# A change to a kernel

A Trainium2 kernel in raw Bass. Each change is traced through the code before it is run; then its result is given, and at the end why.

## The inputs

The reference program's inputs, by name, type and shape:

~~~text
x: float32 [64, 128, 256]
adj: float32 [64, 128, 128]
L0_gnn_Wq: float32 [256, 256]
L0_gnn_bq: float32 [256]
L0_gnn_Wk: float32 [256, 256]
L0_gnn_bk: float32 [256]
L0_gnn_Wv: float32 [256, 256]
L0_gnn_bv: float32 [256]
L0_gnn_Wo: float32 [256, 256]
L0_gnn_bo: float32 [256]
L0_gnn_g1: float32 [256]
L0_gnn_b1: float32 [256]
L0_gnn_g2: float32 [256]
L0_gnn_b2: float32 [256]
L0_gnn_Wf1: float32 [256, 1024]
L0_gnn_bf1: float32 [1024]
L0_gnn_Wf2: float32 [1024, 256]
L0_gnn_bf2: float32 [256]
L1_gnn_W1: float32 [256, 256]
L1_gnn_a_src1: float32 [8, 32]
L1_gnn_a_dst1: float32 [8, 32]
L1_gnn_g1: float32 [256]
L1_gnn_b1: float32 [256]
L1_gnn_W2: float32 [256, 256]
L1_gnn_a_src2: float32 [1, 256]
L1_gnn_a_dst2: float32 [1, 256]
L1_gnn_g2: float32 [256]
L1_gnn_b2: float32 [256]
~~~

## The kernel

This version passes the check below. Parts that the changes do not touch are left out, as marked.

~~~python
from contextlib import ExitStack
import concourse.bass as bass
from concourse import mybir
F32 = mybir.dt.float32
F32R = mybir.dt.float32r
ALU = mybir.AluOpType
ACT = mybir.ActivationFunctionType
AX = mybir.AxisListType.X
P = 128
D = 256
KT = D // P
G = 4
W4 = G * P
H = 8
HD = D // H
HA = HD + 1
FF = 4 * D
FT = FF // P
LOGIT_SCALE = HD ** -0.5
LOG_3_4 = -0.2876820724517809
EXP_LIMIT = 66.0
AVW = 96
ROWS = 40
TROW = 96
def wait_for(eng, sem, value):
    if isinstance(value, int) and value <= 0:
        return
    eng.wait_ge(sem, value)
def build(nc, x, adj, wq, bq, wk, bk, wv, bv, wo, bo, g1, b1, g2, b2, wf1, bf1, wf2, bf2,
          w1, as1, ad1, lg1, lb1, w2, as2, ad2, lg2, lb2, out):
    NG = x.shape[0]
    NC = NG // G
    assert x.shape[1:] == (P, D) and NC >= 4 and NC % 2 == 0
    ctx = ExitStack()
    with ctx:
        def sb(name, shape, dt=F32):
            return ctx.enter_context(nc.sbuf_tensor(name, shape, dt))
        def sem(name):
            return ctx.enter_context(nc.semaphore(name))
        def psum(name):
            return ctx.enter_context(nc.psum_tensor(name, [P, 512], F32))
# ... lines 42 to 64 left out
        rstd = sb("rstd", [P, G])
        neg_mr = sb("neg_mr", [P, G])
        xn = sb("xn", [P, G, D])
        xh = sb("xh", [P, KT, W4], F32R)
        xl = sb("xl", [P, KT, W4], F32R)
        REGION = 52 * 1024
# ... lines 71 to 74 left out
            def alloc(name, shape, dt=F32):
                t = nc.alloc_sbuf_tensor_at(name, shape, dt, offset=at[0])
                n = 4
                for d in shape[1:]:
                    n *= d
                at[0] += (n + 31) // 32 * 32
                assert at[0] - base_of_region <= REGION, name
                return t
# ... lines 83 to 117 left out
        gt_sb = [o(f"gt{r}", [P, G, P]) for r in range(2)]
        hb = [o(f"hb{r}", [P, G * H * HA + AVW - HA]) for r in range(2)]
        bq_sb = [o(f"bqs{r}", [P, G, 24]) for r in range(2)]
        rp = [o(f"rp{r}", [ROWS, W4], F32R) for r in range(2)]
        tmx = o("tmx", [24, G])
        tms = o("tms", [ROWS, G])
        u_sb = o("u_sb", [ROWS, W4])
        rb = o("rb", [P, W4])
        pp = [o(f"pp{r}", [P, G, P]) for r in range(2)]
        atc = [o(f"atc{r}", [P, D]) for r in range(2)]
        crec = o("crec", [P, G, H])
        y_sb = [o(f"y{r}", [P, G, D]) for r in range(2)]
        F = [psum("F0"), psum("F1")]
        BK = ctx.enter_context(nc.psum_tensor("BK", [P, 6, 512], F32))
        L_ps = BK[:, 0:2, :].rearrange("p a (h n) -> p (a h) n", n=P)
        ET_ps = BK[:, 2:4, :].rearrange("p a (h n) -> p (a h) n", n=P)
        O_ps = BK[:, 4, 0:H * HA].rearrange("p (h c) -> p h c", c=HA)
        def head_out(bank, h):
            return BK[:, bank, h * HA:h * HA + AVW]
        def head_in(t, g, h):
            return t[:, (g * H + h) * HA:(g * H + h) * HA + AVW]
        WO_ps = BK[:, 5, 0:D]
        w_in = [sem("w_in_qkvo"), sem("w_in_ff"), sem("w_in_l1"), sem("w_in_small")]
        s_ident = sem("s_ident")
        setup_dve = sem("setup_dve")
        setup_pe = sem("setup_pe")
        x_in = [sem("x_in0"), sem("x_in1")]
        adj_ld = [sem("adj_ld0"), sem("adj_ld1")]
        ln_st, ln_mv, ln_ve, ln_rs, ln_xn, ln_t, ln_xh, ln_xl = (
            sem(n) for n in ("ln_st", "ln_mv", "ln_ve", "ln_rs", "ln_xn", "ln_t", "ln_xh", "ln_xl"))
        ln_mr = sem("ln_mr")
        ln_nm = sem("ln_nm")
        adj_t = sem("adj_t")
        sp_gates = sem("sp_gates")
        kd_ld = [sem("kd_ld0"), sem("kd_ld1")]
        a_et, a_ft, a_qk, a_qkev, a_v, a_vev = (sem(n) for n in ("a_et", "a_ft", "a_qk", "a_qkev", "a_v", "a_vev"))
        a_l, a_mx, a_nm, a_e, a_tt, a_pt, a_o, a_rs, a_ri, a_att, a_at, a_ah, a_al, a_wo, a_x = (
            sem(n) for n in ("a_l", "a_mx", "a_nm", "a_e", "a_tt", "a_pt", "a_o", "a_rs", "a_ri", "a_att",
                             "a_at", "a_ah", "a_al", "a_wo", "a_x"))
        b_h, b_gh, b_gl, b_o, b_x = (sem(n) for n in ("b_h", "b_gh", "b_gl", "b_o", "b_x"))
        c_gt, c_st_done, c_rows, c_rb, c_bqt, c_bq, c_h, c_hb, c_one, c_zero = (
            sem(n) for n in ("c_gt", "c_st_done", "c_rows", "c_rb", "c_bqt", "c_bq", "c_h", "c_hb", "c_one", "c_zero"))
        c_bc, c_pp, c_o, c_rec, c_att, c_x = (sem(n) for n in ("c_bc", "c_pp", "c_o", "c_rec", "c_att", "c_x"))
        d_bc, d_pp, d_o, d_rec, d_y = (sem(n) for n in ("d_bc", "d_pp", "d_o", "d_rec", "d_y"))
        y_out = [sem("y_out0"), sem("y_out1")]
        CA, CB, CC, CD = 0, NC, 2 * NC, 3 * NC
        EPS = {CA: eps_l0, CB: eps_l0, CC: eps_l1, CD: eps_l1}
        def xs(i, g):
            return x_all[:, bass.ds((i * G + g) * D, D)]
        def chunks(eng, step, n=NC):
            for i in range(2):
                step(i, 0, i)
            with eng.Fori(1, n // 2 - 1) as t:
                step(t * 2, t, 0)
                step(t * 2 + 1, t, 1)
            for i in range(n - 2, n):
                step(i, n // 2 - 1, i % 2)
# ... lines 175 to 179 left out
        def _(dve):
            def stats(c, i, g):
                dve.bn_stats(st[:, g, :], xs(i, g)).then_inc(ln_st, 1)
            def aggr(c):
                for g in range(G):
                    dve.bn_aggr(mv[:, g, :], st[:, g, :]).then_inc(ln_mv, 1)
            def normalise(c, i):
                dve.wait_ge(ln_rs, c + 1)
                wait_for(dve, ln_t, c * KT)
                for g in range(G):
                    dve.tensor_scalar(xn[:, g, :], xs(i, g), mv[:, g, 0:1], rstd[:, g:g + 1],
                                      ALU.subtract, ALU.mult).then_inc(ln_xn, 1)
            def ln_lo(c):
                for kt in range(KT):
                    dve.wait_ge(ln_xh, c * KT + kt + 1)
                    dve.tensor_tensor(xl[:, kt, :], F[kt][:], xh[:, kt, :].bitcast(F32), ALU.subtract).then_inc(ln_xl, 1)
            steps = [0]
            def done(ins):
                steps[0] += 1
                ins.then_inc(setup_dve, 1)
            def settle():
                dve.wait_ge(setup_dve, steps[0])
# ... lines 202 to 295 left out
            def a_ft_out(i, par):
                dve.wait_ge(a_et, i + 1)
                f = ft_sb[par][:].rearrange("p g n -> p (g n)")
                dve.scalar_tensor_tensor(out=f, in0=F[0][:], scalar=1.0 / 3.0, in1=f, op0=ALU.add, op1=ALU.mult).then_inc(a_ft, 1)
            def a_max(s):
                dve.wait_ge(a_l, s + 1)
                dve.tensor_reduce(mx[:], L_ps, AX, ALU.max).then_inc(a_mx, 1)
                dve.wait_ge(a_mx, s + 1)
                wait_for(dve, a_e, s)
                dve.tensor_scalar(nmx[:], mx[:], -LOGIT_SCALE, None, ALU.mult).then_inc(a_nm, 1)
            def a_norm(s):
                dve.wait_ge(a_o, s + 1)
                dve.tensor_scalar(rsum[:], O_ps[:, :, HD], 1e-6, None, ALU.max).then_inc(a_rs, 1)
                dve.wait_ge(a_rs, s + 1)
                dve.reciprocal(rinv[:], rsum[:]).then_inc(a_ri, 1)
                dve.wait_ge(a_ri, s + 1)
                wait_for(dve, a_at, s)
                dve.tensor_tensor(att[:].rearrange("p (h d) -> p h d", d=HD), O_ps[:, :, 0:HD],
                                  rinv[:].unsqueeze(2).to_broadcast([P, H, HD]), ALU.mult).then_inc(a_att, 1)
            def a_al_out(s):
                dve.wait_ge(a_ah, s + 1)
                dve.tensor_tensor(al[:], WO_ps, ah[:].bitcast(F32), ALU.subtract).then_inc(a_al, 1)
            def a_pt_out(s, par, g):
                dve.wait_ge(a_tt, s + 1)
                wait_for(dve, a_o, s)
                dve.tensor_tensor(pt_sb[:], ET_ps, ft_sb[par][:, g, :].unsqueeze(1).to_broadcast([P, H, P]), ALU.mult).then_inc(a_pt, 1)
            def a_resid(i, g, s):
                dve.wait_ge(a_wo, s + 1)
                dve.tensor_tensor(xs(i, g), WO_ps, xs(i, g), ALU.add).then_inc(a_x, 1)
            def a_ln(i, g, half, par):
                final = isinstance(i, int) and i == NC - 1
# ... lines 327 to 375 left out
            def b_step(i, half, par):
                final = isinstance(i, int) and i == NC - 1
                nxt = 0 if final else i + 1
                for f in range(FT):
                    if f == 2:
                        dve.wait_ge(ln_st, (i + CB + 2) * G)
                    dve.wait_ge(b_gh, i * FT + f + 1)
                    dve.tensor_tensor(gl[:, f, :], gf[f % 2][:], gh[:, f, :].bitcast(F32), ALU.subtract).then_inc(b_gl, 1)
                    if f == 0:
                        dve.wait_ge(*((b_x, G) if final else (a_x, (i + 2) * G)))
                    if f < 2:
                        stats(i + CB + 1, nxt, 2 * f)
                        stats(i + CB + 1, nxt, 2 * f + 1)
                    if f == 2:
                        aggr(i + CB + 1)
                    if f == 4:
                        normalise(i + CB + 1, nxt)
                if not final:
                    ln_lo(i + CB + 1)
                for g in range(G):
                    dve.wait_ge(b_o, i * G + g + 1)
                    dve.tensor_tensor(xs(i, g), BK[:, 4 + g % 2, 0:D], xs(i, g), ALU.add).then_inc(b_x, 1)
            ln_lo(CB)
            chunks(dve, b_step)
            def rows_max(e):
                dve.wait_ge(c_st_done, e + 1)
                dve.tensor_reduce(tmx[:], F[1][TROW:TROW + 24, :].rearrange("p (g n) -> p g n", n=P), AX, ALU.max).then_inc(c_rows, 1)
                dve.wait_ge(c_rows, e * 7 + 1)
                dve.tensor_scalar(tms[0:24, :], tmx[:], sgn[0:24, 0:1], None, ALU.mult).then_inc(c_rows, 1)
                dve.tensor_copy(tms[32:40, :], tmx[0:8, :]).then_inc(c_rows, 1)
            def rows_exponent(e, layer):
                dve.wait_ge(c_rows, e * 7 + 3)
                dve.scalar_tensor_tensor(out=u_sb[:].rearrange("p (g n) -> p g n", n=P),
                                         in0=F[1][0:ROWS, :].rearrange("p (g n) -> p g n", n=P), scalar=cb[layer][:, 0:1],
                                         in1=tms[:].unsqueeze(2).to_broadcast([ROWS, G, P]), op0=ALU.add, op1=ALU.add).then_inc(c_rows, 1)
                dve.wait_ge(c_rows, e * 7 + 4)
                dve.tensor_scalar(u_sb[:], u_sb[:], scl[:, 0:1], EXP_LIMIT, ALU.mult, ALU.min).then_inc(c_rows, 1)
            def rows_split(e, par):
                dve.wait_ge(c_rb, e + 1)
                dve.tensor_copy(rp[par][:], rb[0:ROWS, :]).then_inc(c_rows, 1)
                dve.wait_ge(c_rows, e * 7 + 6)
                dve.tensor_tensor(rp[par][32:40, :], rb[32:40, :], rp[par][32:40, :].bitcast(F32), ALU.subtract).then_inc(c_rows, 1)
            def hb_view(par, layer):
                if layer == 0:
                    return hb[par][:, 0:G * H * HA].rearrange("p (g h c) -> p g h c", g=G, h=H)
                return hb[par][:, 0:G * (D + 1)].rearrange("p (g h c) -> p g h c", g=G, h=1)
            def bq_out(e, par, layer):
                heads = (H, 1)[layer]
                dve.wait_ge(c_bqt, e + 1)
                dve.tensor_copy(bq_sb[par][:], F[1][:].rearrange("p (g c) -> p g c", c=P)[:, :, 0:24]).then_inc(c_bq, 1)
                dve.wait_ge(c_bq, e + 1)
                dve.tensor_copy(hb_view(par, layer)[:, :, :, D // heads], bq_sb[par][:, :, 8:8 + heads]).then_inc(c_one, 1)
            def hb_out(e, par, n):
                dve.wait_ge(c_h, e * 2 + n + 1)
                for g in range(2 * n, 2 * n + 2):
                    r = dve.tensor_tensor(hb_view(par, 0)[:, g, :, 0:HD],
                                          F[n][:, (g % 2) * D:(g % 2 + 1) * D].rearrange("p (h d) -> p h d", h=H),
                                          bq_sb[par][:, g, 8:8 + H].unsqueeze(2).to_broadcast([P, H, HD]), ALU.mult)
                r.then_inc(c_hb, 1)
            def next_stats(i, first, graphs):
                final = isinstance(i, int) and i == NC - 1
                if final and first == CD:
                    return
                if graphs[0] == 0:
                    if first == CD:
                        dve.wait_ge(c_x, (i + 2) * G)
                    else:
                        dve.wait_ge(*((c_x, G) if final else (b_x, (i + 2) * G)))
                for g in graphs:
                    stats(i + first + 1, 0 if final else i + 1, g)
            def split_and_aggr(i, par, first):
                more = not (isinstance(i, int) and i == NC - 1 and first == CD)
                if more:
                    dve.wait_ge(ln_st, (i + first + 2) * G)
                rows_split(i + (first - CC), par)
                if more:
                    aggr(i + first + 1)
            def c1_front(i, par, h):
                if h == 0:
                    ln_lo(i + CC)
                if h == 1:
                    next_stats(i, CC, (0, 1))
                if h == 2:
                    next_stats(i, CC, (2, 3))
                if h == 3:
                    rows_max(i)
                if h == 4:
                    rows_exponent(i, 0)
                if h == 5:
                    split_and_aggr(i, par, CC)
                if h == 6:
                    bq_out(i, par, 0)
                    hb_out(i, par, 0)
                if h == 7:
                    hb_out(i, par, 1)
            def c_scale(i, par, h):
                dve.wait_ge(c_bc, i * H + h + 1)
                dve.wait_ge(c_gt, i + 1)
                wait_for(dve, c_o, i * H + (h - 1))
                for g in range(G):
                    r = dve.scalar_tensor_tensor(out=pp[h % 2][:, g, :], in0=BK[:, h % 2, g * P:(g + 1) * P],
                                                 scalar=bq_sb[par][:, g, 16 + h:17 + h], in1=gt_sb[par][:, g, :],
                                                 op0=ALU.max, op1=ALU.mult)
                r.then_inc(c_pp, 1)
            def c_norm(i):
                for g in range(G):
                    o_ps = BK[:, 2 + g, 0:H * HA].rearrange("p (h c) -> p h c", c=HA)
                    dve.wait_ge(c_o, (i + 1) * H)
                    dve.reciprocal(crec[:, g, :], o_ps[:, :, HD]).then_inc(c_rec, 1)
                for g in range(G):
                    o_ps = BK[:, 2 + g, 0:H * HA].rearrange("p (h c) -> p h c", c=HA)
                    dve.wait_ge(c_rec, i * G + g + 1)
                    wait_for(dve, c_x, i * G + (g - 1))
                    dve.tensor_tensor(atc[g % 2][:].rearrange("p (h d) -> p h d", d=HD), o_ps[:, :, 0:HD],
                                      crec[:, g, :].unsqueeze(2).to_broadcast([P, H, HD]), ALU.mult).then_inc(c_att, 1)
            def c1_step(i, half, par):
                back = not (isinstance(i, int) and i == 0)
                for h in range(H):
                    if back:
                        c_scale(i - 1, 1 - par, h)
                    c1_front(i, par, h)
                if back:
                    c_norm(i - 1)
            dve.wait_ge(b_x, NG)
            dve.memset(tms[:], 0.0).then_inc(c_zero, 1)
            dve.memset(rb[:], 0.0).then_inc(c_zero, 1)
            for r in range(2):
                dve.memset(hb[r][:, G * H * HA:], 0.0).then_inc(c_zero, 1)
            dve.wait_ge(c_zero, 4)
            chunks(dve, c1_step)
# ... lines 506 to 508 left out
            def d_scale(i, par):
                dve.wait_ge(d_bc, i + 1)
                dve.wait_ge(c_gt, i + NC + 1)
                wait_for(dve, d_o, i * G)
                for g in range(G):
                    dve.scalar_tensor_tensor(out=pp[0][:, g, :], in0=BK[:, 0, g * P:(g + 1) * P],
                                             scalar=bq_sb[par][:, g, 16:17], in1=gt_sb[par][:, g, :],
                                             op0=ALU.max, op1=ALU.mult).then_inc(d_pp, 1)
            def d_norm(i, half, par, graphs):
                for g in graphs:
                    dve.wait_ge(d_o, i * G + g + 1)
                    dve.reciprocal(crec[:, g, 0:1], BK[:, 2 + g, D:D + 1]).then_inc(d_rec, 1)
                if graphs[0] == 0:
                    wait_for(dve, y_out[par], half * 16)
                for g in graphs:
                    dve.wait_ge(d_rec, i * G + g + 1)
                    dve.scalar_tensor_tensor(out=y_sb[par][:, g, :], in0=BK[:, 2 + g, 0:D], scalar=crec[:, g, 0:1],
                                             in1=xs(i, g), op0=ALU.mult, op1=ALU.add).then_inc(d_y, 1)
            def c2_step(i, half, par):
                back = not (isinstance(i, int) and i == 0)
                if back:
                    d_scale(i - 1, 1 - par)
                ln_lo(i + CD)
                next_stats(i, CD, (0, 1, 2, 3))
                rows_max(i + NC)
                rows_exponent(i + NC, 1)
                if back:
                    d_norm(i - 1, half - (1 - par), 1 - par, (0, 1))
                split_and_aggr(i, par, CD)
                if back:
                    d_norm(i - 1, half - (1 - par), 1 - par, (2, 3))
                bq_out(i + NC, par, 1)
            chunks(dve, c2_step)
            d_scale(NC - 1, 1)
            d_norm(NC - 1, NC // 2 - 1, 1, (0, 1, 2, 3))
        @block.sync
        def _(sp):
            def gate(sem, value):
                if isinstance(value, int) and value <= 0:
                    return
                sp.wait_ge(sem, value)
                sp.sem_inc(sp_gates, 1)
            def kp(w):
                return w.rearrange("(k p) n -> p k n", p=P)
            for w, name in ((wq, "wq"), (wk, "wk"), (wv, "wv"), (wo, "wo")):
                sp.dma_start(stage[name][:], kp(w)).then_inc(w_in[0], 16)
            def load_adj(i, half, par):
                sp.dma_start(adj_in[par][:], adj[bass.ds(i * G, G)].rearrange("g p n -> p g n")).then_inc(adj_ld[par], 16)
            def load_a(i, half, par):
# ... lines 558 to 561 left out
                load_adj(i, half, par)
                if isinstance(i, int) and i == 0:
                    for w, name in ((wf1, "wf1"), (wf2, "wf2")):
                        sp.dma_start(stage[name][:], kp(w)).then_inc(w_in[1], 16)
                    for w, name in ((w1, "w1"), (w2, "w2")):
                        sp.dma_start(stage[name][:], kp(w)).then_inc(w_in[2], 16)
            def spread_k(i, par):
                gate(a_qkev, i * 4 + 4)
                for g in range(G):
                    gate(a_l, i * G + (g - 1))
                    for r in range(4):
                        rows = slice(HD * r, HD * r + HD)
                        sp.dma_start(kd_sb[g % 2][rows, :, r, :], k_sb[par][rows, :, g * P:(g + 1) * P]).then_inc(kd_ld[g % 2], 16)
            def a_step(i, half, par):
                if not (isinstance(i, int) and i == NC - 1):
                    load_a(i + 1, half + par, 1 - par)
                if not (isinstance(i, int) and i == 0):
                    spread_k(i - 1, 1 - par)
# ... lines 580 to 583 left out
            for first in (CC, CD):
                def load_c(i, half, par, first=first):
                    gate(adj_t, i + (first - CB - 1))
                    load_adj(i, half, par)
                    if first == CD:
                        store(i, half, par)
                def store(i, half, par):
                    if isinstance(i, int) and i == 0:
                        return
                    gate(d_y, i * G)
                    sp.dma_start(out[bass.ds(i * G - G, G)].rearrange("g p d -> p g d"), y_sb[1 - par][:]).then_inc(y_out[1 - par], 16)
                chunks(sp, load_c)
            gate(d_y, NC * G)
            sp.dma_start(out[(NC - 1) * G:NC * G].rearrange("g p d -> p g d"), y_sb[1][:]).then_inc(y_out[1], 16)
            sp.wait_ge(y_out[0], 16 * (NC // 2))
            sp.wait_ge(y_out[1], 16 * (NC // 2))
        @block.gpsimd
        def _(pool):
            pool.memset(ident[:], 0.0).then_inc(s_ident, 1)
            pool.memset(neg_half[:], -0.5).then_inc(s_ident, 1)
            pool.memset(eps_l0[:], 1e-5).then_inc(s_ident, 1)
            pool.memset(eps_l1[:], 1e-6).then_inc(s_ident, 1)
            pool.memset(zero_g[:], 0.0).then_inc(s_ident, 1)
            pool.wait_ge(s_ident, 5)
            pool.affine_select(out=ident[:], in_=ident[:], compare_op=ALU.not_equal, fill=1.0, base=0,
                               pattern=[[-1, P]], channel_multiplier=1).then_inc(s_ident, 1)
            def rstd_of(c, eps):
                pool.wait_ge(ln_mv, c * G + G)
                pool.tensor_tensor(ve[:], mv[:, :, 1], eps[:], ALU.add).then_inc(ln_ve, 1)
                pool.wait_ge(ln_ve, c + 1)
                pool.tensor_tensor(rstd[:], ve[:], neg_half[:], ALU.pow).then_inc(ln_rs, 1)
            def neg_mean_of(c):
                pool.wait_ge(ln_rs, c + 1)
                pool.tensor_tensor(ve[:], mv[:, :, 0], rstd[:], ALU.mult).then_inc(ln_mr, 1)
                pool.wait_ge(ln_mr, c - CC)
                pool.tensor_tensor(neg_mr[:], zero_g[:], ve[:], ALU.subtract).then_inc(ln_nm, 1)
            rstd_of(0, EPS[CA])
            for first, last in ((CA, NC - 1), (CB, NC - 1), (CC, NC - 1), (CD, NC - 1)):
                def norms(i, half, par, first=first):
                    final = isinstance(i, int) and i == NC - 1
                    if not (final and first == CD):
                        if first >= CC:
                            pool.wait_ge(ln_xn, (i + first + 1) * G)
                        rstd_of(i + first + 1, EPS[first + NC] if final else EPS[first])
                        if first >= CC:
                            neg_mean_of(i + first + 1)
                    if first == CC and not (isinstance(i, int) and i == 0):
                        residual(i - 1)
                def residual(i):
                    for g in range(G):
                        pool.wait_ge(c_att, i * G + g + 1)
                        pool.tensor_tensor(xs(i, g), atc[g % 2][:], xs(i, g), ALU.add).then_inc(c_x, 1)
                chunks(pool, norms)
                if first == CC:
                    residual(NC - 1)
        @block.scalar
        def _(act):
            for vec, at in small_cols:
# ... lines 642 to 648 left out
            def ln_hi(c):
                for kt in range(KT):
                    act.wait_ge(ln_t, c * KT + kt + 1)
                    act.activation(xh[:, kt, :], F[kt][:], ACT.Copy).then_inc(ln_xh, 1)
            def a_adj(i, par):
                act.wait_ge(adj_t, i + 1)
                act.activation(ft_sb[par][:].rearrange("p g n -> p (g n)"), F[0][:], ACT.Exp,
                               bias=exp_bias[:, 0:1], scale=2.0).then_inc(a_et, 1)
            def a_qk_out(i, par, n):
                dst = (q_sb, k_sb)[n // 2][par][:, n % 2, :]
                act.wait_ge(a_qk, i * 4 + n + 1)
                act.activation(dst, F[(n + 1) % 2][:], ACT.Identity, bias=bcol[:, n:n + 1]).then_inc(a_qkev, 1)
            def a_v_out(i, par, n):
                act.wait_ge(a_v, i * 2 + n + 1)
                for e in range(2):
                    r = act.activation(v_sb[par][:, (2 * n + e) * H * HA:(2 * n + e + 1) * H * HA].rearrange("p (h c) -> p h c", c=HA)[:, :, 0:HD],
                                       F[1 - n][:, e * D:(e + 1) * D].rearrange("p (h c) -> p h c", c=HD), ACT.Copy)
                r.then_inc(a_vev, 1)
            def a_front(i, par, g):
                if g == 0:
                    a_adj(i, par)
                    a_qk_out(i, par, 0)
                if g == 1:
                    a_qk_out(i, par, 2)
                if g == 2:
                    a_v_out(i, par, 0)
            def a_front_early(i, par, g):
                if g == 0:
                    ln_hi(i + CA)
                if g == 1:
                    a_qk_out(i, par, 1)
                if g == 2:
                    a_qk_out(i, par, 3)
                if g == 3:
                    a_v_out(i, par, 1)
            def a_exps(s):
                act.wait_ge(a_nm, s + 1)
                wait_for(act, a_tt, s)
                for h in range(H):
                    r = act.activation(e_sb[:, h, :], L_ps[:, h, :], ACT.Exp, bias=nmx[:, h:h + 1], scale=LOGIT_SCALE)
                r.then_inc(a_e, 1)
            def a_ah_out(s):
                act.wait_ge(a_at, s + 1)
                act.activation(ah[:], WO_ps, ACT.Copy).then_inc(a_ah, 1)
            def a_step(i, half, par):
                for g in range(G):
# ... lines 695 to 700 left out
                    if g > 0:
                        a_front_early(i, par, g)
                    if not (first or (isinstance(s, int) and s == 0)):
                        a_ah_out(s - 1)
                    a_front(i, par, g)
# ... lines 706 to 712 left out
            def b_step(i, half, par):
                for f in range(FT):
                    act.wait_ge(b_h, i * FT + f + 1)
                    if f == 0:
                        wait_for(act, b_o, i * G)
                    wait_for(act, b_gl, i * FT + (f - 1))
                    act.activation(gf[f % 2][:], BK[:, f % 4, :], ACT.Gelu, bias=bcol[:, 6 + f:7 + f])
                    act.activation(gh[:, f, :], BK[:, f % 4, :], ACT.Gelu, bias=bcol[:, 6 + f:7 + f]).then_inc(b_gh, 1)
                if not (isinstance(i, int) and i == NC - 1):
                    ln_hi(i + CB + 1)
            ln_hi(CB)
            act.wait_ge(a_x, NG)
            chunks(act, b_step)
            def normalise(c, i):
                act.wait_ge(ln_nm, c - CC)
                act.wait_ge(ln_t, c * KT)
                for g in range(G):
                    act.activation(xn[:, g, :], xs(i, g), ACT.Identity, scale=rstd[:, g:g + 1],
                                   bias=neg_mr[:, g:g + 1]).then_inc(ln_xn, 1)
            def c_front(i, par, first):
                c = i + first
                ln_hi(c)
                act.wait_ge(adj_t, c - NC + 1)
                act.activation(gt_sb[par][:].rearrange("p g n -> p (g n)"), F[0][:], ACT.Exp).then_inc(c_gt, 1)
                act.wait_ge(c_rows, (c - CC) * 7 + 5)
                act.activation(rb[0:ROWS, :], u_sb[:], ACT.Exp).then_inc(c_rb, 1)
                final = isinstance(i, int) and i == NC - 1
                if not (final and first == CD):
                    normalise(c + 1, 0 if final else i + 1)
            def d_hb(i, par):
                e = i + NC
                act.wait_ge(c_bq, e + 1)
                for n in (1, 0):
                    act.wait_ge(c_h, e * 2 + 2 - n)
                    for g in range(2 * n, 2 * n + 2):
                        r = act.activation(hb[par][:, g * (D + 1):g * (D + 1) + D],
                                           (F[0], BK[:, 1, :])[n][:, (g % 2) * D:(g % 2 + 1) * D],
                                           ACT.Copy, scale=bq_sb[par][:, g, 8:9])
                    r.then_inc(c_hb, 1)
            act.wait_ge(c_zero, 4)
            def c1_step(i, half, par):
                c_front(i, par, CC)
            chunks(act, c1_step)
            def c2_step(i, half, par):
                c_front(i, par, CD)
                d_hb(i, par)
            chunks(act, c2_step)
        @block.tensor
        def _(pe):
            def three(dst, w_hi, w_lo, m_hi, m_lo, start, stop):
                pe.matmul(dst, w_hi, m_hi, start=start, stop=False)
                pe.matmul(dst, w_hi, m_lo, start=False, stop=False)
                return pe.matmul(dst, w_lo, m_hi, start=False, stop=stop)
            def wide(dst, name, at):
                hi, lo = whl[name]
                for kt in range(KT):
                    r = three(dst, hi[:, kt, at:at + P], lo[:, kt, at:at + P], xh[:, kt, :], xl[:, kt, :], kt == 0, kt == KT - 1)
                return r
            def tall(dst, name, g, bias, start):
                hi, lo = whl[name]
                if bias is not None:
                    pe.matmul(dst, ones33[:], row_bias[bias][:], start=start, stop=False, skip_group_check=True)
                for kt in range(KT):
                    n = slice(g * P, (g + 1) * P)
                    pe.matmul(dst, xh[:, kt, n], hi[:, kt, :], start=start and bias is None and kt == 0, stop=False, skip_group_check=True)
                    pe.matmul(dst, xl[:, kt, n], hi[:, kt, :], start=False, stop=False, skip_group_check=True)
                    r = pe.matmul(dst, xh[:, kt, n], lo[:, kt, :], start=False, stop=(kt == KT - 1), skip_group_check=True)
                return r
            def ln_turn(c):
                pe.wait_ge(ln_xn, c * G + G)
                for kt in range(KT):
                    for g in range(G):
                        r = pe.transpose(F[kt][:, g * P:(g + 1) * P], xn[:, g, kt * P:(kt + 1) * P], ident[:])
                    r.then_inc(ln_t, 1)
# ... lines 787 to 808 left out
            def a_proj(i, n):
                wait_for(pe, *(((ln_xl, (i + CA) * KT + 2)), (a_ft, i + 1), (a_qkev, i * 4 + 1), (a_qkev, i * 4 + 2))[n])
                wide(F[(n + 1) % 2][:], ("wq", "wk")[n // 2], (n % 2) * P).then_inc(a_qk, 1)
            def a_vproj(i, n):
                pe.wait_ge(a_qkev, i * 4 + 3 + n)
                for e in range(2):
                    r = tall(F[1 - n][:, e * D:(e + 1) * D], "wv", 2 * n + e, None, e == 0)
                r.then_inc(a_v, 1)
            def adj_turn(c, half, par, first):
                before = {CA: 0, CC: NC // 2, CD: NC}[first]
                pe.wait_ge(adj_ld[par], (half + 1 + before) * 16)
                pe.wait_ge(ln_xl, c * KT + 1)
                for g in range(G):
                    r = pe.transpose(F[0][:, g * P:(g + 1) * P], adj_in[par][:, g, :], ident[:])
                r.then_inc(adj_t, 1)
            def a_front_a(i, half, par, g):
                if g == 0:
                    wait_for(pe, a_vev, i * 2)
                    ln_turn(i + CA)
                if g == 1:
                    a_proj(i, 1)
                if g == 2:
                    a_proj(i, 3)
                if g == 3:
                    a_vproj(i, 1)
            def a_front_b(i, half, par, g):
                if g == 0:
                    adj_turn(i + CA, half, par, CA)
                    a_proj(i, 0)
                if g == 1:
                    a_proj(i, 2)
                if g == 2:
                    a_vproj(i, 0)
            def a_logits(s, i, par, g):
                pe.wait_ge(a_qkev, i * 4 + 4)
                wait_for(pe, a_e, s)
                pe.wait_ge(kd_ld[g % 2], (i * 2 + (g // 2 + 1)) * 64)
                for t in range(2):
                    r = pe.matmul(BK[:, t, :], q_sb[par][:, t, g * P:(g + 1) * P], kd_sb[g % 2][:, t].rearrange("p h n -> p (h n)"),
                                  start=True, stop=True)
                r.then_inc(a_l, 1)
            def a_turn(s):
                pe.wait_ge(a_e, s + 1)
                wait_for(pe, a_pt, s)
                for h in range(H):
                    r = pe.transpose(ET_ps[:, h, :], e_sb[:, h, :], ident[:])
                r.then_inc(a_tt, 1)
            def a_av(s, i, par, g):
                pe.wait_ge(a_vev, i * 2 + 2)
                pe.wait_ge(a_pt, s + 1)
                wait_for(pe, a_att, s)
                for h in range(H):
                    r = pe.matmul(head_out(4, h), pt_sb[:, h, :], head_in(v_sb[par], g, h), start=True, stop=True)
                r.then_inc(a_o, 1)
            def a_attn_turn(s):
                pe.wait_ge(a_att, s + 1)
                wait_for(pe, a_x, s)
                for kt in range(KT):
                    r = pe.transpose(BK[:, 5, kt * P:(kt + 1) * P], att[:, kt * P:(kt + 1) * P], ident[:])
                r.then_inc(a_at, 1)
            def a_out(s):
                pe.wait_ge(a_al, s + 1)
                hi, lo = whl["wo"]
                pe.matmul(WO_ps, ones33[:], row_bias["bo"][:], start=True, stop=False)
                for kt in range(KT):
                    n = slice(kt * P, (kt + 1) * P)
                    pe.matmul(WO_ps, ah[:, n], hi[:, kt, :], start=False, stop=False)
                    pe.matmul(WO_ps, al[:, n], hi[:, kt, :], start=False, stop=False)
                    r = pe.matmul(WO_ps, ah[:, n], lo[:, kt, :], start=False, stop=(kt == KT - 1))
                r.then_inc(a_wo, 1)
# ... lines 879 to 906 left out
            def b_step(i, half, par):
                pe.wait_ge(ln_xl, (i + CB) * KT + 2)
                for f in range(FT):
                    wait_for(pe, b_gh, i * FT + (f - 3))
                    wide(BK[:, f % 4, :], "wf1", f * P).then_inc(b_h, 1)
                if not (isinstance(i, int) and i == NC - 1):
                    ln_turn(i + CB + 1)
                hi, lo = whl["wf2"]
                for g in range(G):
                    dst = BK[:, 4 + g % 2, 0:D]
                    n = slice(g * P, (g + 1) * P)
                    wait_for(pe, b_x, i * G + (g - 1))
                    pe.matmul(dst, ones33[:], row_bias["bf2"][:], start=True, stop=False)
                    for f in range(FT):
                        pe.wait_ge(b_gl, i * FT + f + 1)
                        pe.matmul(dst, gh[:, f, n], hi[:, f, :], start=False, stop=False)
                        pe.matmul(dst, gl[:, f, n], hi[:, f, :], start=False, stop=False)
                        r = pe.matmul(dst, gh[:, f, n], lo[:, f, :], start=False, stop=(f == FT - 1))
                    r.then_inc(b_o, 1)
            pe.wait_ge(a_vev, 2 * NC)
            ln_turn(CB)
            pe.wait_ge(a_x, NG)
            chunks(pe, b_step)
            def c_turn(i, first):
                c, e = i + first, i + (first - CC)
                wait_for(pe, c_hb, e * 2)
                if isinstance(c, int) and c == CC:
                    pe.wait_ge(ln_xl, c * KT)
                ln_turn(c)
            def c_st(i, first, kt):
                pe.wait_ge(ln_xl, (i + first) * KT + 2)
                hi, lo = whl[("wst1", "wst2")[(first - CC) // NC]]
                r = three(F[1][:], hi[:, kt, :], lo[:, kt, :], xh[:, kt, :], xl[:, kt, :], kt == 0, kt == KT - 1)
                if kt == KT - 1:
                    r.then_inc(c_st_done, 1)
            def c_b_turn(i, first):
                pe.wait_ge(c_rb, i + (first - CC) + 1)
                for g in range(G):
                    r = pe.transpose(F[1][:, g * P:(g + 1) * P], rb[:, g * P:(g + 1) * P], ident[:])
                r.then_inc(c_bqt, 1)
            def c1_front(i, half, par, h):
                if h == 0:
                    c_turn(i, CC)
                if h == 1:
                    adj_turn(i + CC, half, par, CC)
                    c_st(i, CC, 0)
                if h == 2:
                    c_st(i, CC, 1)
                if h == 3:
                    pe.wait_ge(c_gt, i + 1)
                if h == 5:
                    c_b_turn(i, CC)
                if h == 6:
                    pe.wait_ge(c_bq, i + 1)
                if h in (3, 4, 6, 7):
                    g = (3, 4, 6, 7).index(h)
                    r = tall(F[g // 2][:, (g % 2) * D:(g % 2 + 1) * D], "w1", g, "c1", g % 2 == 0)
                    if g % 2 == 1:
                        r.then_inc(c_h, 1)
            def c_bcast(i, par, h):
                pe.wait_ge(c_rows, i * 7 + 7)
                wait_for(pe, c_pp, i * H + (h - 1))
                pe.matmul(BK[:, h % 2, :], sel[:, h, :], rp[par][:], start=True, stop=True).then_inc(c_bc, 1)
            def c_av(i, par, h):
                pe.wait_ge(c_pp, i * H + h + 1)
                if h == 0:
                    pe.wait_ge(c_hb, i * 2 + 2)
                    pe.wait_ge(c_one, i + 1)
                for g in range(G):
                    if h == 0:
                        wait_for(pe, c_att, i * G + (g - G + 1))
                    r = pe.matmul(head_out(2 + g, h), pp[h % 2][:, g, :], head_in(hb[par], g, h), start=True, stop=True)
                r.then_inc(c_o, 1)
            def c1_step(i, half, par):
                back = not (isinstance(i, int) and i == 0)
                if back:
                    c_bcast(i - 1, 1 - par, 0)
                for h in range(H):
                    if back and h < H - 1:
                        c_bcast(i - 1, 1 - par, h + 1)
                    c1_front(i, half, par, h)
                    if back:
                        c_av(i - 1, 1 - par, h)
            pe.wait_ge(b_x, NG)
            chunks(pe, c1_step)
            last = (NC - 1) % 2
            c_bcast(NC - 1, last, 0)
            for h in range(H):
                if h < H - 1:
                    c_bcast(NC - 1, last, h + 1)
                c_av(NC - 1, last, h)
            def d_bcast(i, par):
                pe.wait_ge(c_rows, (i + NC) * 7 + 7)
                wait_for(pe, d_pp, i * G)
                pe.matmul(BK[:, 0, :], sel[:, 0, :], rp[par][:], start=True, stop=True).then_inc(d_bc, 1)
            def d_av(i, par, g):
                if g == 0:
                    pe.wait_ge(c_hb, (i + NC) * 2 + 2)
                    pe.wait_ge(c_one, i + NC + 1)
                pe.wait_ge(d_pp, i * G + g + 1)
                wait_for(pe, d_y, i * G + (g - G + 1))
                pe.matmul(BK[:, 2 + g, 0:D + 1], pp[0][:, g, :], hb[par][:, g * (D + 1):(g + 1) * (D + 1)],
                          start=True, stop=True).then_inc(d_o, 1)
            def d_h(dst, n):
                for g in range(2 * n, 2 * n + 2):
                    r = tall(dst[:, (g % 2) * D:(g % 2 + 1) * D], "w2", g, "c2", g % 2 == 0)
                r.then_inc(c_h, 1)
            def c2_step(i, half, par):
                back = not (isinstance(i, int) and i == 0)
                if back:
                    d_bcast(i - 1, 1 - par)
                c_turn(i, CD)
                if back:
                    d_av(i - 1, 1 - par, 0)
                    d_av(i - 1, 1 - par, 1)
                for kt in range(KT):
                    c_st(i, CD, kt)
                if back:
                    d_av(i - 1, 1 - par, 2)
                    d_av(i - 1, 1 - par, 3)
                adj_turn(i + CD, half, par, CD)
                d_h(BK[:, 1, :], 1)
                c_b_turn(i, CD)
                pe.wait_ge(c_gt, i + NC + 1)
                d_h(F[0][:], 0)
            pe.wait_ge(c_att, NG)
            chunks(pe, c2_step)
            d_bcast(NC - 1, last)
            for g in range(G):
                d_av(NC - 1, last, g)
_INS = ['x', 'adj', 'L0_gnn_Wq', 'L0_gnn_bq', 'L0_gnn_Wk', 'L0_gnn_bk', 'L0_gnn_Wv', 'L0_gnn_bv', 'L0_gnn_Wo', 'L0_gnn_bo',
        'L0_gnn_g1', 'L0_gnn_b1', 'L0_gnn_g2', 'L0_gnn_b2', 'L0_gnn_Wf1', 'L0_gnn_bf1', 'L0_gnn_Wf2', 'L0_gnn_bf2',
        'L1_gnn_W1', 'L1_gnn_a_src1', 'L1_gnn_a_dst1', 'L1_gnn_g1', 'L1_gnn_b1',
        'L1_gnn_W2', 'L1_gnn_a_src2', 'L1_gnn_a_dst2', 'L1_gnn_g2', 'L1_gnn_b2']
def kernel(**inputs):
# ... lines 1042 to 1047 left out
    for name in _INS:
        a = _np.ascontiguousarray(inputs[name])
        arrays[f"in_{name}_dram"] = a
        args.append(nc.dram_tensor(f"in_{name}_dram", a.shape, _mybir.dt.from_np(a.dtype), kind="ExternalInput").ap())
    args.append(nc.dram_tensor("out_0_dram", inputs["x"].shape, _mybir.dt.float32, kind="ExternalOutput").ap())
# ... lines 1053 to 1056 left out
~~~

## The check

Each version is built for the chip and then run in the instruction-level simulator with its race detector on. The run must end, and the outputs must be finite and agree with the reference within bounds. A version can fail by a data race, a semaphore race, a deadlock, NaN or inf, wrong values, a read of memory that it has not written, or a refusal by the build. The simulator fills memory that was never written with NaN and refuses most reads of bytes that still belong to an earlier tile.

## Change 1, to the kernel above

~~~diff
--- before.py
+++ after.py
@@ -132,6 +132,7 @@
         L_ps = BK[:, 0:2, :].rearrange("p a (h n) -> p (a h) n", n=P)
         ET_ps = BK[:, 2:4, :].rearrange("p a (h n) -> p (a h) n", n=P)
         O_ps = BK[:, 4, 0:H * HA].rearrange("p (h c) -> p h c", c=HA)
+        D_O = (3, 4, 5, 3)
         def head_out(bank, h):
             return BK[:, bank, h * HA:h * HA + AVW]
         def head_in(t, g, h):
@@ -157,6 +158,7 @@
         b_h, b_gh, b_gl, b_o, b_x = (sem(n) for n in ("b_h", "b_gh", "b_gl", "b_o", "b_x"))
         c_gt, c_st_done, c_rows, c_rb, c_bqt, c_bq, c_h, c_hb, c_one, c_zero = (
             sem(n) for n in ("c_gt", "c_st_done", "c_rows", "c_rb", "c_bqt", "c_bq", "c_h", "c_hb", "c_one", "c_zero"))
+        c_rp, c_lo = sem("c_rp"), sem("c_lo")
         c_bc, c_pp, c_o, c_rec, c_att, c_x = (sem(n) for n in ("c_bc", "c_pp", "c_o", "c_rec", "c_att", "c_x"))
         d_bc, d_pp, d_o, d_rec, d_y = (sem(n) for n in ("d_bc", "d_pp", "d_o", "d_rec", "d_y"))
         y_out = [sem("y_out0"), sem("y_out1")]
@@ -400,21 +402,16 @@
             def rows_max(e):
                 dve.wait_ge(c_st_done, e + 1)
                 dve.tensor_reduce(tmx[:], F[1][TROW:TROW + 24, :].rearrange("p (g n) -> p g n", n=P), AX, ALU.max).then_inc(c_rows, 1)
-                dve.wait_ge(c_rows, e * 7 + 1)
+                dve.wait_ge(c_rows, e * 5 + 1)
                 dve.tensor_scalar(tms[0:24, :], tmx[:], sgn[0:24, 0:1], None, ALU.mult).then_inc(c_rows, 1)
                 dve.tensor_copy(tms[32:40, :], tmx[0:8, :]).then_inc(c_rows, 1)
             def rows_exponent(e, layer):
-                dve.wait_ge(c_rows, e * 7 + 3)
+                dve.wait_ge(c_rows, e * 5 + 3)
                 dve.scalar_tensor_tensor(out=u_sb[:].rearrange("p (g n) -> p g n", n=P),
                                          in0=F[1][0:ROWS, :].rearrange("p (g n) -> p g n", n=P), scalar=cb[layer][:, 0:1],
                                          in1=tms[:].unsqueeze(2).to_broadcast([ROWS, G, P]), op0=ALU.add, op1=ALU.add).then_inc(c_rows, 1)
-                dve.wait_ge(c_rows, e * 7 + 4)
+                dve.wait_ge(c_rows, e * 5 + 4)
                 dve.tensor_scalar(u_sb[:], u_sb[:], scl[:, 0:1], EXP_LIMIT, ALU.mult, ALU.min).then_inc(c_rows, 1)
-            def rows_split(e, par):
-                dve.wait_ge(c_rb, e + 1)
-                dve.tensor_copy(rp[par][:], rb[0:ROWS, :]).then_inc(c_rows, 1)
-                dve.wait_ge(c_rows, e * 7 + 6)
-                dve.tensor_tensor(rp[par][32:40, :], rb[32:40, :], rp[par][32:40, :].bitcast(F32), ALU.subtract).then_inc(c_rows, 1)
             def hb_view(par, layer):
                 if layer == 0:
                     return hb[par][:, 0:G * H * HA].rearrange("p (g h c) -> p g h c", g=G, h=H)
@@ -443,11 +440,11 @@
                         dve.wait_ge(*((c_x, G) if final else (b_x, (i + 2) * G)))
                 for g in graphs:
                     stats(i + first + 1, 0 if final else i + 1, g)
-            def split_and_aggr(i, par, first):
+            def rows_max_and_aggr(i, first):
                 more = not (isinstance(i, int) and i == NC - 1 and first == CD)
                 if more:
                     dve.wait_ge(ln_st, (i + first + 2) * G)
-                rows_split(i + (first - CC), par)
+                rows_max(i + (first - CC))
                 if more:
                     aggr(i + first + 1)
             def c1_front(i, par, h):
@@ -458,11 +455,9 @@
                 if h == 2:
                     next_stats(i, CC, (2, 3))
                 if h == 3:
-                    rows_max(i)
+                    rows_max_and_aggr(i, CC)
                 if h == 4:
                     rows_exponent(i, 0)
-                if h == 5:
-                    split_and_aggr(i, par, CC)
                 if h == 6:
                     bq_out(i, par, 0)
                     hb_out(i, par, 0)
@@ -515,14 +510,13 @@
                                              scalar=bq_sb[par][:, g, 16:17], in1=gt_sb[par][:, g, :],
                                              op0=ALU.max, op1=ALU.mult).then_inc(d_pp, 1)
             def d_norm(i, half, par, graphs):
-                for g in graphs:
-                    dve.wait_ge(d_o, i * G + g + 1)
-                    dve.reciprocal(crec[:, g, 0:1], BK[:, 2 + g, D:D + 1]).then_inc(d_rec, 1)
                 if graphs[0] == 0:
                     wait_for(dve, y_out[par], half * 16)
                 for g in graphs:
+                    dve.wait_ge(d_o, i * G + g + 1)
+                    dve.reciprocal(crec[:, g, 0:1], BK[:, D_O[g], D:D + 1]).then_inc(d_rec, 1)
                     dve.wait_ge(d_rec, i * G + g + 1)
-                    dve.scalar_tensor_tensor(out=y_sb[par][:, g, :], in0=BK[:, 2 + g, 0:D], scalar=crec[:, g, 0:1],
+                    dve.scalar_tensor_tensor(out=y_sb[par][:, g, :], in0=BK[:, D_O[g], 0:D], scalar=crec[:, g, 0:1],
                                              in1=xs(i, g), op0=ALU.mult, op1=ALU.add).then_inc(d_y, 1)
             def c2_step(i, half, par):
                 back = not (isinstance(i, int) and i == 0)
@@ -530,14 +524,13 @@
                     d_scale(i - 1, 1 - par)
                 ln_lo(i + CD)
                 next_stats(i, CD, (0, 1, 2, 3))
-                rows_max(i + NC)
+                rows_max_and_aggr(i, CD)
                 rows_exponent(i + NC, 1)
                 if back:
                     d_norm(i - 1, half - (1 - par), 1 - par, (0, 1))
-                split_and_aggr(i, par, CD)
+                bq_out(i + NC, par, 1)
                 if back:
                     d_norm(i - 1, half - (1 - par), 1 - par, (2, 3))
-                bq_out(i + NC, par, 1)
             chunks(dve, c2_step)
             d_scale(NC - 1, 1)
             d_norm(NC - 1, NC // 2 - 1, 1, (0, 1, 2, 3))
@@ -627,8 +620,14 @@
                         rstd_of(i + first + 1, EPS[first + NC] if final else EPS[first])
                         if first >= CC:
                             neg_mean_of(i + first + 1)
+                    if first >= CC:
+                        rows_lo(i + (first - CC), par)
                     if first == CC and not (isinstance(i, int) and i == 0):
                         residual(i - 1)
+                def rows_lo(e, par):
+                    pool.wait_ge(c_rp, e + 1)
+                    pool.tensor_tensor(rp[par][32:40, :], rb[32:40, :], rp[par][32:40, :].bitcast(F32), ALU.subtract).then_inc(c_lo, 1)
+                    pool.wait_ge(c_lo, e + 1)
                 def residual(i):
                     for g in range(G):
                         pool.wait_ge(c_att, i * G + g + 1)
@@ -723,30 +722,38 @@
             ln_hi(CB)
             act.wait_ge(a_x, NG)
             chunks(act, b_step)
-            def normalise(c, i):
+            def normalise(i, first, graphs):
+                if isinstance(i, int) and i == NC - 1:
+                    if first == CD:
+                        return
+                    nxt = 0
+                else:
+                    nxt = i + 1
+                c = i + first + 1
                 act.wait_ge(ln_nm, c - CC)
                 act.wait_ge(ln_t, c * KT)
-                for g in range(G):
-                    act.activation(xn[:, g, :], xs(i, g), ACT.Identity, scale=rstd[:, g:g + 1],
+                for g in graphs:
+                    act.activation(xn[:, g, :], xs(nxt, g), ACT.Identity, scale=rstd[:, g:g + 1],
                                    bias=neg_mr[:, g:g + 1]).then_inc(ln_xn, 1)
             def c_front(i, par, first):
                 c = i + first
                 ln_hi(c)
                 act.wait_ge(adj_t, c - NC + 1)
                 act.activation(gt_sb[par][:].rearrange("p g n -> p (g n)"), F[0][:], ACT.Exp).then_inc(c_gt, 1)
-                act.wait_ge(c_rows, (c - CC) * 7 + 5)
+                normalise(i, first, (0, 1))
+                act.wait_ge(c_rows, (c - CC) * 5 + 5)
+                wait_for(act, c_lo, c - CC)
                 act.activation(rb[0:ROWS, :], u_sb[:], ACT.Exp).then_inc(c_rb, 1)
-                final = isinstance(i, int) and i == NC - 1
-                if not (final and first == CD):
-                    normalise(c + 1, 0 if final else i + 1)
+                act.activation(rp[par][:], u_sb[:], ACT.Exp).then_inc(c_rp, 1)
+                normalise(i, first, (2, 3))
             def d_hb(i, par):
                 e = i + NC
                 act.wait_ge(c_bq, e + 1)
-                for n in (1, 0):
-                    act.wait_ge(c_h, e * 2 + 2 - n)
+                for n in range(2):
+                    act.wait_ge(c_h, e * 2 + 1 + n)
                     for g in range(2 * n, 2 * n + 2):
                         r = act.activation(hb[par][:, g * (D + 1):g * (D + 1) + D],
-                                           (F[0], BK[:, 1, :])[n][:, (g % 2) * D:(g % 2 + 1) * D],
+                                           BK[:, 1 + n, (g % 2) * D:(g % 2 + 1) * D],
                                            ACT.Copy, scale=bq_sb[par][:, g, 8:9])
                     r.then_inc(c_hb, 1)
             act.wait_ge(c_zero, 4)
@@ -929,7 +936,10 @@
             chunks(pe, b_step)
             def c_turn(i, first):
                 c, e = i + first, i + (first - CC)
-                wait_for(pe, c_hb, e * 2)
+                if first == CC or isinstance(i, int) and i == 0:
+                    wait_for(pe, c_hb, e * 2)
+                else:
+                    pe.wait_ge(c_bq, e)
                 if isinstance(c, int) and c == CC:
                     pe.wait_ge(ln_xl, c * KT)
                 ln_turn(c)
@@ -964,7 +974,8 @@
                     if g % 2 == 1:
                         r.then_inc(c_h, 1)
             def c_bcast(i, par, h):
-                pe.wait_ge(c_rows, i * 7 + 7)
+                pe.wait_ge(c_rp, i + 1)
+                pe.wait_ge(c_lo, i + 1)
                 wait_for(pe, c_pp, i * H + (h - 1))
                 pe.matmul(BK[:, h % 2, :], sel[:, h, :], rp[par][:], start=True, stop=True).then_inc(c_bc, 1)
             def c_av(i, par, h):
@@ -996,7 +1007,8 @@
                     c_bcast(NC - 1, last, h + 1)
                 c_av(NC - 1, last, h)
             def d_bcast(i, par):
-                pe.wait_ge(c_rows, (i + NC) * 7 + 7)
+                pe.wait_ge(c_rp, i + NC + 1)
+                pe.wait_ge(c_lo, i + NC + 1)
                 wait_for(pe, d_pp, i * G)
                 pe.matmul(BK[:, 0, :], sel[:, 0, :], rp[par][:], start=True, stop=True).then_inc(d_bc, 1)
             def d_av(i, par, g):
@@ -1004,12 +1016,16 @@
                     pe.wait_ge(c_hb, (i + NC) * 2 + 2)
                     pe.wait_ge(c_one, i + NC + 1)
                 pe.wait_ge(d_pp, i * G + g + 1)
-                wait_for(pe, d_y, i * G + (g - G + 1))
-                pe.matmul(BK[:, 2 + g, 0:D + 1], pp[0][:, g, :], hb[par][:, g * (D + 1):(g + 1) * (D + 1)],
+                if g == 3:
+                    pe.wait_ge(d_y, i * G + 1)
+                else:
+                    wait_for(pe, d_y, i * G + (g - G + 1 if g else 0))
+                pe.matmul(BK[:, D_O[g], 0:D + 1], pp[0][:, g, :], hb[par][:, g * (D + 1):(g + 1) * (D + 1)],
                           start=True, stop=True).then_inc(d_o, 1)
-            def d_h(dst, n):
+            def d_h(i, n):
+                wait_for(pe, c_hb, (i + NC) * 2)
                 for g in range(2 * n, 2 * n + 2):
-                    r = tall(dst[:, (g % 2) * D:(g % 2 + 1) * D], "w2", g, "c2", g % 2 == 0)
+                    r = tall(BK[:, 1 + n, (g % 2) * D:(g % 2 + 1) * D], "w2", g, "c2", g % 2 == 0)
                 r.then_inc(c_h, 1)
             def c2_step(i, half, par):
                 back = not (isinstance(i, int) and i == 0)
@@ -1017,18 +1033,16 @@
                     d_bcast(i - 1, 1 - par)
                 c_turn(i, CD)
                 if back:
-                    d_av(i - 1, 1 - par, 0)
-                    d_av(i - 1, 1 - par, 1)
+                    for g in range(3):
+                        d_av(i - 1, 1 - par, g)
+                adj_turn(i + CD, half, par, CD)
                 for kt in range(KT):
                     c_st(i, CD, kt)
+                d_h(i, 0)
                 if back:
-                    d_av(i - 1, 1 - par, 2)
                     d_av(i - 1, 1 - par, 3)
-                adj_turn(i + CD, half, par, CD)
-                d_h(BK[:, 1, :], 1)
                 c_b_turn(i, CD)
-                pe.wait_ge(c_gt, i + NC + 1)
-                d_h(F[0][:], 0)
+                d_h(i, 1)
             pe.wait_ge(c_att, NG)
             chunks(pe, c2_step)
             d_bcast(NC - 1, last)
~~~

### Trace

**1. The hunks in order.**
- `D_O = (3, 4, 5, 3)`: banks of BK for layer-2 outputs, formerly `2 + g`.
- New semaphores `c_rp`, `c_lo`.
- DVE: `c_rows` goes from 7 to 5 per chunk; `rows_split` is removed; `rows_max_and_aggr` moves `aggr` (buffer `mv`) earlier.
- `d_norm`: reciprocal and output interleaved per graph, banks `D_O[g]`. `bq_out` moves before `d_norm(2,3)`.
- Pool: `rows_lo` writes `rp[par][32:40]`, before `residual`.
- ACT: `normalise` splits into (0,1) and (2,3) around the exponentials; a second Exp writes `rp[par]`; `d_hb` reads banks 1 and 2, n in order.
- PE: `c_turn` waits `c_bq` in layer 2; `c_bcast`/`d_bcast` wait `c_rp`, `c_lo`; `d_av` waits change; `d_h` writes banks 1 and 2; `c2_step` is reordered.

**2. Row counters.** `rows_max` increments `c_rows` three times, `rows_exponent` twice. For e=0 the waits are 1, 3, 4 and ACT's 5; for e=1 they are 6, 8, 9, 10; for the last, e=2NC-1, ACT waits 10NC. The former 6th and 7th increments belonged to `rows_split`, and their PE waits now name `c_rp` and `c_lo`. The counts agree.

**3. New operands.** ACT's `activation(rp[par][:], u_sb[:], ACT.Exp)` is SBUF to SBUF over 40 partitions, with float32r output as in `ln_hi`. Pool's subtract has three operands starting at partition 32, all in SBUF, so the Trainium skill's ban on GpSimd access to PSUM (its PSUM page) is not touched. Values: hi is the rounded exponential, `rb` the full one of the same `u_sb`, and lo is their difference, which is the old arithmetic. Rows 0–31 keep the rounded value as before.

**4. Can `u_sb` be overwritten before ACT's second Exp reads it?** DVE lost its wait on `c_rb` with `rows_split`. `bq_out(e)` waits `c_bqt`, which follows only `c_rb`, the first Exp. The stronger chain is `c_scale(e, ·, 0)`: it waits `c_bc >= e*H+1`, and PE's `c_bcast` first does `pe.wait_ge(c_rp, i + 1)`. In DVE's `c1_step(e+1)` that comes at h=0, while `rows_exponent(e+1)` is at h=4. In layer 2, `d_scale(i - 1)` opens `c2_step(i)` and waits `d_bc`, behind `c_rp >= i+NC`. At the layer border lines 506–508 are left out, but `ln_lo(CD)` needs `ln_t` from PE, whose program already passed `c_bcast(NC - 1, last, 0)`. Ordered everywhere.

**5. `rb` and `rp` reuse.** ACT writes `rb` for e after `c_lo >= e`, so `rows_lo(e-1)` has read it. PE's `c_b_turn(e-1)` also read it: `c_rows >= 5e+5` follows DVE's `bq_out(e-1)`, which waited `c_bqt >= e`. `rp[par]` was last read by the broadcasts of e-2; DVE's `c_scale(e-2)` or `d_scale(e-2)` consumed every one of those before `rows_exponent(e)`. Pool waits only `c_rp`, yet reads `rb` of the Exp before it; ScalarE's queue is strict FIFO by the Trainium skill's PSUM page, and `c_rp` sits on the later instruction. First use of the overlaid `rp`: ACT passes `act.wait_ge(c_zero, 4)`, behind DVE's `b_x >= NG`.

**6. Is `aggr` too early for `mv`?** `aggr(c+1)` overwrites what Pool's `neg_mean_of(c)` reads. DVE has already done `ln_lo(c)`, which needs `ln_xh`, hence `ln_t`, hence all four `ln_xn` of c, and ACT's `normalise` waited `ln_nm` for them. For c=CC the normalising engine is DVE itself, behind `ln_rs`. `rstd` and `neg_mr` change only after Pool's `ln_xn >= (i+first+1)*G`, which counts both halves. ACT's halves write `xn` after `ln_t >= c*KT`. No overlap remains.

**7. Layer 1 cycle check.** ACT's early `normalise(i, CC, (0,1))` needs Pool, which needs `aggr` at DVE h=3, which needs `c_st_done` from PE h=2. PE h=3 waits `c_gt`, incremented before that normalise. PE h=5 waits `c_rb`, needing DVE h=4; `c_scale(i-1, 4)` there needs broadcast 4, issued at PE h=3, and `c_o` through head 2 or 3, issued earlier. Pool's `rows_lo(i)` now precedes `residual(i-1)`; `c_rp(i+1)` does not need that residual, and the final `next_stats` needs `c_x >= G`, supplied by `norms(1)`. No cycle.

**8. F banks in layer 2.** `c_turn(i)` for i>0 waits `c_bq >= i+NC`, the end of DVE's read of F[1]. F[0] was read by ACT's `gt_sb` Exp, and PE's `c_gt` wait is gone. PE's `c_b_turn(i-1)` waited `c_rb`, later on ACT's FIFO than that Exp. `adj_turn` waits `ln_xl >= c*KT+1` before F[0]; `c_st` waits +2 before F[1]. PE's old `d_h` reads of `xh` and `xl` precede the new `ln_t`, and PE matmuls complete in order by the skill's TensorE page. The old wait's role is covered.

**9. BK banks in layer 2.** `d_h(i, n)` writes bank 1+n after `c_hb >= (i+NC)*2`, so both `d_hb(i-1)` reads ended; at i=0 `pe.wait_ge(c_att, NG)` clears the layer-1 use of bank 2, and bank 1 follows `c_pp`. ACT's counts `e*2+1+n` match PE's order 0, 1. For `d_av` at i=1: g=0 (bank 3) waits `d_y >= 4`; g=1 (bank 4) waits 2, so old graph 1 is out; g=2 (bank 5) waits 3; g=3 (bank 3) waits 5, so the new graph 0 is out. At i=0, g=0..2 skip and g=3 waits 1. `D_O` agrees in reader and writer.

**10. Layer 2 cycle check.** PE step i: `d_bcast(i-1)`, `c_turn`, `d_av` 0–2, `adj_turn`, `c_st`, `d_h(i,0)`, `d_av` 3, `c_b_turn`, `d_h(i,1)`. DVE: `d_scale`, `ln_lo`, statistics, `rows_max`, `rows_exponent`, `d_norm(0,1)`, `bq_out`, `d_norm(2,3)`. Graph 3 needs `d_y` from `d_norm(0,1)`, whose inputs PE issued already; `bq_out` needs `c_b_turn`, whose `c_rb` needs only `rows_exponent`, `c_lo` and early normalise. ACT reaches `d_hb(i-1)` after `normalise(2,3)`, and both `c_h` increments come from PE step i-1. In the tail, `d_norm(NC-1, ..., (0,1,2,3))` finishes graph 0's `d_y` before waiting for graph 3, thanks to the merged loop. With two separate loops it would have hung; it does not.

**11. `hb`, `bq_sb`, `pp`, `gt_sb`.** `hb[par]` was read by `d_av(i-2)` in PE step i-1, before `c_bqt` and `c_h` of i. `bq_sb[par]` was read by `d_hb(i-2)`, behind the `d_o` that `d_norm(i-2)` awaited. `d_scale(i)` waits `d_o >= i*G`, past the late graph-3 read of `pp[0]`. `gt_sb[par]` is rewritten after `adj_t`, itself after `ln_xl` and thus after `d_scale(i-1)`.

**12. Weighing.** Nothing found breaks an order, count or operand rule. The riskiest new access is ACT's second read of `u_sb`, closed by `pe.wait_ge(c_rp, i + 1)` in `c_bcast` together with DVE's `c_bc` wait. The double use of bank 3 is closed by `pe.wait_ge(d_y, i * G + 1)`. The forecast is a pass, with residual doubt over unprinted lines and builder checks.

Verdict before the run: it passes the check (chance of passing: 88 in 100).

### Result

The version passed the check.

## Why change 1 passed

A near version failed with a data race:

~~~text
RaceCondition: Serialization hazard (Pool instruction with Q7 core 0 reading SBUF partitions 32-47 then Pool instruction with Q7 core 2 reading SBUF partitions 32-47): the earlier instruction is Pool instruction #87 and engine Pool is only synchronized with Pool instructions through #86 when the current instruction issues; two Q7 cores both reading, or both writing, the same 16 SBUF partitions at the same time can corrupt data and hang the Pool engine (seen on trn2 hardware). Make the Pool engine wait for the earlier instruction's completion before it issues the current one.
Earlier instruction:
[cut]
~~~

From that version to this one:

~~~diff
--- before.py
+++ after.py
@@ -628,4 +628,5 @@
                     pool.wait_ge(c_rp, e + 1)
                     pool.tensor_tensor(rp[par][32:40, :], rb[32:40, :], rp[par][32:40, :].bitcast(F32), ALU.subtract).then_inc(c_lo, 1)
+                    pool.wait_ge(c_lo, e + 1)
                 def residual(i):
                     for g in range(G):
~~~

The weak place is the Pool neighbour of the new `rows_lo`. Its subtract runs on `rp[par][32:40, :]`; by the message, an operand starting at partition 32 puts Q7 core 0 on partitions 32-47. Pool's other tensor instructions around it start at partition 0, where core 2 serves those partitions.

The near version lacks only `pool.wait_ge(c_lo, e + 1)` after the subtract. Its message says that Pool was synchronized only through #86 when the later instruction issued. Likely #87 is `rows_lo` and the later one is `residual`'s first `tensor_tensor`, since `residual` waits only on `c_att` of the previous chunk, which does not imply `c_lo` for this one. Ids are not mapped to lines.

The rule comes from the message; the Trainium skill's GPSIMD page supports the half that consecutive Pool instructions are no barrier between cores. The wait makes Pool see the subtract complete first.

The other direction is ordered too: ACT's `normalise(i, first, (0, 1))` waits `ln_nm` before the instruction that raises `c_rp`. Where no new `ln_nm` comes, in the last chunk of layer 2, the previous `c_lo` wait covers it.

The kernel before the change did this subtraction on DVE, in `rows_split`. A chip run of either version: not run.

The trace in hindsight. The forecast was right. 

The outcome rested on steps 4 to 11, whose counts for `c_rows`, `c_rp`, `c_lo`, `d_y` and the banks of `D_O` hold on recounting. They never reached the Pool hazard: step 3 noted that the operands start at partition 32 but drew no conclusion about Q7 cores, and the wait after the subtract went unexamined. Step 12 therefore named `u_sb` as riskiest, while the near version failed elsewhere.

Step 5's overlay remark leans on left-out lines, as does the border in step 4, though that closes through `ln_lo(CD)`. The pass settles, in the simulator only, the doubts about unprinted lines and builder checks.

To carry over. When an instruction on a partition slice that does not start at 0 moves to Pool, list the Pool instructions before and after it, and check that a completion wait or an explicit drain on Pool separates it from each one in which a different Q7 core would read the same 16 partitions that it reads, or write the same 16 that it writes.
